# A change to a kernel

A Trainium2 kernel in Tile for eight cores. Each change is traced through the code before it is run; then its result is given, and at the end why.

## The inputs

From the reference program:

~~~python
kernel_name = 'mk_flamingo_gated_d1_seqx_r8_f94d82'
~~~

The reference program's inputs, by name, type and shape, before any split over the cores:

~~~text
x: bfloat16 [64, 128, 128]
ctx_1024: bfloat16 [64, 77, 128]
g_xattn: bfloat16 [1]
g_ffn: bfloat16 [1]
L0_xattn_Wk: bfloat16 [128, 128]
L0_xattn_Wq: bfloat16 [128, 128]
L0_xattn_Wv: bfloat16 [128, 128]
L0_ffn_sim_matrix: bfloat16 [128, 16]
L0_ffn_gates: bfloat16 [16]
L0_ffn_q_proj: bfloat16 [16, 128, 128]
L0_ffn_k_proj: bfloat16 [16, 128, 128]
L0_ffn_v_proj: bfloat16 [16, 128, 128]
L0_ffn_o_proj: bfloat16 [16, 128, 128]
~~~

## The kernel

This version passes the check below.

~~~python
import concourse.bass as bass
from concourse import mybir
from contextlib import ExitStack
from concourse.masks import make_identity
from concourse.libnrt import PhysicalAddress, logical_to_physical_core_id
from concourse.replica_groups import get_dma_mask_from_physical
BF = mybir.dt.bfloat16
F32 = mybir.dt.float32
ALU = mybir.AluOpType
ACTF = mybir.ActivationFunctionType
AX = mybir.AxisListType
ET = mybir.EngineType
NB = 8
C = 128
E = 16
EP = 8
CTX = 77
EPS = 1e-5
LN2 = 0.6931471805599453
RS = 1.0 / (128.0 ** 0.5)
GROUPS = [[0], [1, 2], [3, 4], [5, 6], [7]]
NG = len(GROUPS)
VIA_PE = (0, 1)
def input_shard_spec():
    ax = ("core_a", "core_b", "hbm")
    return {"x": (ax, None, None), "ctx_1024": (ax, None, None)}
def kernel(tc, ins, outs):
    nc = tc.nc
    out = outs[0]
    x, ctx = ins["x"], ins["ctx_1024"]
    V_, A_, P_ = nc.vector, nc.scalar, nc.gpsimd
    with ExitStack() as es:
        cp = es.enter_context(tc.sbuf_pool(name="const", bufs=1))
        sb = es.enter_context(tc.sbuf_pool(name="work", bufs=3))
        keep = es.enter_context(tc.sbuf_pool(name="keep", bufs=1))
        dr = es.enter_context(tc.tile_pool(name="dram", bufs=1, space=bass.MemoryType.DRAM))
        psm = es.enter_context(tc.psum_pool(name="psm", bufs=5))
        pbg = es.enter_context(tc.psum_pool(name="pbg", bufs=1))
        def small(shape, dt, name):
            return psm.tile(shape, dt, name=name, tag="sm")
        def const(shape, dt, name):
            return cp.tile(shape, dt, name=name)
        recv = [keep.tile([128, 8, len(gr) * C], BF, name=f"recv{p}") for p, gr in enumerate(GROUPS)]
        cc = es.enter_context(tc.collective(replica_groups=[list(range(8))], shared_outs=[r[:] for r in recv], sems=NG))
        xs0 = const([128, 1, C], BF, "xs0")
        xs1 = const([128, NB - 1, C], BF, "xs1")
        cx0 = const([CTX, 1, C], BF, "cx0")
        cx1 = const([CTX, NB - 1, C], BF, "cx1")
        wq = const([128, 128], BF, "wq")
        wk = const([128, 128], BF, "wk")
        wv = const([128, 128], BF, "wv")
        sim = const([64, 2, E], BF, "sim")
        gts = const([128, E], BF, "gts")
        gx = const([128, 1], BF, "gx")
        gf = const([128, 1], BF, "gf")
        wts = {n: [const([128, EP // 2, 2, 128], BF, f"W{n}{i}") for i in range(2)] for n in "qkvo"}
        def xs(b):
            return xs0[:, 0, :] if b == 0 else xs1[:, b - 1, :]
        def cx(b):
            return cx0[:, 0, :] if b == 0 else cx1[:, b - 1, :]
        def wt(n_, ep, j):
            return wts[n_][ep // 4][:, ep % 4, j, :]
        ident = const([128, 128], BF, "ident")
        ones = const([64, 64], F32, "ones")
        lb = const([128, 1], F32, "lb")
        lb12 = const([128, 1], F32, "lb12")
        Sel = const([128, 2, 2, 64], BF, "Sel")
        mv1 = const([128, NB, 2], F32, "mv1")
        rs1 = const([128, NB], F32, "rs1")
        xc = [keep.tile([128, C], F32, name=f"xc{b}") for b in range(NB)]
        rq = const([128, 6], F32, "rq")
        rqm = const([128, 2], F32, "rqm")
        wqc = const([128, 128], BF, "wqc")
        AT = const([128, 128], BF, "AT")
        vm6 = const([128, 6], F32, "vm6")
        vm = const([128, 2], F32, "vm")
        wvE = const([128, C + 1], BF, "wvE")
        sn = const([64, 2, E], BF, "sn")
        sg = const([128, E], F32, "sg")
        sq = const([64, 2, E], F32, "sq")
        rn = const([64, E], F32, "rn")
        tgx = const([128, 1], F32, "tgx")
        tgf = const([128, 1], F32, "tgf")
        xT, cT, G, V = {}, {}, {}, {}
        def stats1(lo, hi):
            for b in range(lo, hi):
                st = sb.tile([128, 6], F32, name=f"st1_{b}", tag="st1")
                V_.bn_stats(out=st[:], in_=xs(b))
                V_.bn_aggr(out=mv1[:, b, :], in_=st[:])
                P_.tensor_scalar(out=xc[b][:], in0=xs(b), scalar1=mv1[:, b, 0:1], scalar2=None, op0=ALU.subtract)
        def scale1(lo, hi):
            r = rs1[:, lo:hi]
            V_.tensor_scalar(out=r, in0=mv1[:, lo:hi, 1], scalar1=EPS, scalar2=128.0, op0=ALU.add, op1=ALU.mult)
            A_.activation(out=r, in_=r, func=ACTF.Ln)
            A_.activation(out=r, in_=r, func=ACTF.Exp, scale=-0.5)
        def tr_x(bs, name):
            ps = small([128, len(bs), 128], BF, "psX" + name)
            for i, b in enumerate(bs):
                nc.tensor.transpose(out=ps[:, i, :], in_=xs(b), identity=ident[:])
            t_ = const([128, len(bs), 128], BF, "xT" + name)
            A_.copy(out=t_[:], in_=ps[:])
            for i, b in enumerate(bs):
                xT[b] = t_[:, i, :]
        def tr_ctx(bs, name):
            ps = small([128, len(bs), CTX + 1], BF, "psC" + name)
            for i, b in enumerate(bs):
                nc.tensor.transpose(out=ps[:, i, 0:CTX], in_=cx(b), identity=ident[0:CTX, 0:CTX])
            t_ = const([128, len(bs), CTX], BF, "cT" + name)
            A_.copy(out=t_[:], in_=ps[:, :, 0:CTX])
            for i, b in enumerate(bs):
                cT[b] = t_[:, i, :]
            return t_
        def keys(t_, bs, lo, hi, name):
            n = hi - lo
            g = const([128, n, CTX], BF, "G" + name)
            ps = small([128, n, CTX], F32, f"psG{name}")
            nc.tensor.matmul(ps[:], lhsT=AT[:], rhs=t_[:, lo:hi, :], start=True, stop=True)
            A_.copy(out=g[:], in_=ps[:])
            for i in range(n):
                G[bs[lo + i]] = g[:, i, :]
        def values(bs, name):
            ps = small([CTX, len(bs), C + 1], F32, "psV" + name)
            for i, b in enumerate(bs):
                nc.tensor.matmul(ps[:, i, :], lhsT=cT[b], rhs=wvE[:], start=True, stop=True)
            v = const([CTX, len(bs), C + 1], BF, "V" + name)
            A_.mul(out=v[:], in_=ps[:], mul=tgx[0:CTX, 0:1])
            for i, b in enumerate(bs):
                V[b] = v[:, i, :]
        def tanh_tail(t_):
            V_.tensor_scalar(out=t_[:], in0=t_[:], scalar1=1.0, scalar2=None, op0=ALU.add)
            V_.reciprocal(out=t_[:], in_=t_[:])
            V_.tensor_scalar(out=t_[:], in0=t_[:], scalar1=-2.0, scalar2=1.0, op0=ALU.mult, op1=ALU.add)
        state = [dict() for _ in range(NG)]
        def front(p):
            d = state[p]
            bs = GROUPS[p]
            n = len(bs)
            b0 = bs[0]
            R = range(n)
            psS = small([128, n, CTX], F32, f"psS{p}")
            for i in R:
                nc.tensor.matmul(psS[:, i, :], lhsT=xT[bs[i]], rhs=G[bs[i]], start=True, stop=True)
            yield
            nb = sb.tile([128, n], F32, name=f"nb{p}", tag="nb")
            V_.tensor_reduce(out=nb[:], in_=psS[:], axis=AX.X, op=ALU.max, negate=True)
            V_.tensor_tensor(out=nb[:], in0=nb[:], in1=rs1[:, b0:b0 + n], op=ALU.mult)
            yield
            P = sb.tile([128, n, CTX], BF, name=f"P{p}", tag="P")
            al = sb.tile([128, n], F32, name=f"al{p}", tag="al")
            for i in R:
                A_.activation(out=P[:, i, :], in_=psS[:, i, :], func=ACTF.Exp, scale=rs1[:, b0 + i:b0 + i + 1], bias=nb[:, i:i + 1], accum_out=al[:, i:i + 1])
            yield
            psP = small([CTX, n, 128], BF, f"psP{p}")
            for i in R:
                nc.tensor.transpose(out=psP[:, i, :], in_=P[:, i, :], identity=ident[:])
            V_.reciprocal(out=al[:], in_=al[:])
            yield
            PT = sb.tile([CTX, n, 128], BF, name=f"PT{p}", tag="PT")
            A_.copy(out=PT[:], in_=psP[:])
            yield
            psAt = small([128, n, C + 1], F32, f"psAt{p}")
            for i in R:
                nc.tensor.matmul(psAt[:, i, :], lhsT=PT[:, i, :], rhs=V[bs[i]], start=True, stop=True)
            yield
            x1c = keep.tile([128, n, C], BF, name=f"x1c{p}")
            for i in R:
                V_.scalar_tensor_tensor(out=x1c[:, i, :], in0=psAt[:, i, 0:C], scalar=al[:, i:i + 1], in1=xc[bs[i]][:], op0=ALU.mult, op1=ALU.add)
            yield
            psH = small([128, 2, n, 128], BF, f"psH{p}")
            for i in R:
                for j in range(2):
                    for s in range(2):
                        nc.tensor.transpose(out=psH[64 * s:64 * s + 64, j, i, :], in_=x1c[:, i, :].rearrange("t (r j) -> t j r", j=2)[:, j, :], identity=ident[:], tile_position=(0, 64 * s))
            ssq = sb.tile([128, n], F32, name=f"ssq{p}", tag="ssq")
            junk = sb.tile([128, n, C], BF, name=f"junk{p}", tag="junk")
            for i in R:
                A_.activation(out=junk[:, i, :], in_=x1c[:, i, :], func=ACTF.Square, accum_out=ssq[:, i:i + 1])
            yield
            hT = sb.tile([128, 2, n, 128], BF, name=f"hT{p}", tag="hT")
            V_.tensor_copy(out=hT[:], in_=psH[:])
            yield
            r2 = keep.tile([128, 2, n], F32, name=f"r2{p}")
            V_.tensor_scalar(out=r2[:, 1, :], in0=ssq[:], scalar1=1.0 / C, scalar2=1e-24 / 128.0 * EPS, op0=ALU.mult, op1=ALU.max)
            V_.tensor_scalar(out=r2[:, 0, :], in0=ssq[:], scalar1=1.0 / C, scalar2=EPS, op0=ALU.mult, op1=ALU.add)
            psL = small([128, n, E], F32, f"psL{p}")
            for i in R:
                for j in range(2):
                    nc.tensor.matmul(psL[:, i, :], lhsT=hT[0:64, j, i, :], rhs=sn[:, j, :], start=j == 0, stop=j == 1)
            A_.activation(out=r2[:], in_=r2[:], func=ACTF.Ln, scale=2.0 ** 40)
            A_.activation(out=r2[:], in_=r2[:], func=ACTF.Exp, scale=-0.5, bias=lb[:, 0:1])
            yield
            L = sb.tile([128, n, E], F32, name=f"L{p}", tag="L")
            m8 = sb.tile([128, n, 8], F32, name=f"m8{p}", tag="m8")
            for i in R:
                V_.scalar_tensor_tensor(out=L[:, i, :], in0=psL[:, i, :], scalar=r2[:, 1, i:i + 1], in1=sg[:], op0=ALU.mult, op1=ALU.subtract)
            for i in R:
                V_.max(out=m8[:, i, :], in_=L[:, i, :])
            yield
            mp = sb.tile([128, n], F32, name=f"mp{p}", tag="mp")
            V_.tensor_scalar(out=mp[:], in0=m8[:, :, 0], scalar1=0.0, scalar2=None, op0=ALU.max)
            ex = sb.tile([128, n, E], F32, name=f"ex{p}", tag="ex")
            for i in R:
                V_.tensor_scalar(out=ex[:, i, :], in0=L[:, i, :], scalar1=0.0, scalar2=mp[:, i:i + 1], op0=ALU.max, op1=ALU.subtract)
            A_.activation(out=ex[:], in_=ex[:], func=ACTF.Exp)
            c4 = sb.tile([128, n], F32, name=f"c4{p}", tag="c4")
            V_.tensor_scalar(out=c4[:], in0=m8[:, :, 0], scalar1=0.0, scalar2=4.0, op0=ALU.is_gt, op1=ALU.mult)
            thr = sb.tile([128, n], F32, name=f"th{p}", tag="th")
            for i in R:
                V_.tensor_scalar(out=thr[:, i:i + 1], in0=c4[:, i:i + 1], scalar1=m8[:, i, 1:2], scalar2=1e-37, op0=ALU.add, op1=ALU.min)
            m1 = keep.tile([128, n], F32, name=f"m1_{p}")
            for i in R:
                V_.scalar_tensor_tensor(out=m1[:, i:i + 1], in0=psAt[:, i, C:C + 1], scalar=al[:, i:i + 1], in1=mv1[:, b0 + i, 0:1], op0=ALU.mult, op1=ALU.add)
            yield
            sw = sb.tile([128, n], F32, name=f"sw{p}", tag="sw")
            for i in R:
                V_.scalar_tensor_tensor(out=ex[:, i, :], in0=L[:, i, :], scalar=thr[:, i:i + 1], in1=ex[:, i, :], op0=ALU.is_ge, op1=ALU.mult, accum_out=sw[:, i:i + 1])
            V_.reciprocal(out=sw[:], in_=sw[:])
            yield
            if p in VIA_PE:
                wr = sb.tile([128, n, 8, 2, EP], BF, name=f"wr{p}", tag=f"wr{p}")
            else:
                wr = sb.tile([128, 2, EP, n], BF, name=f"wr{p}", tag="wr")
            for i in R:
                src = ex[:, i, :].rearrange("t (ep s) -> t s ep", s=2)
                dst = wr[:, :, :, i]
                if p in VIA_PE:
                    dst = wr[:, i]
                    src = src.unsqueeze(1).to_broadcast([128, 8, 2, EP])
                V_.tensor_scalar(out=dst, in0=src, scalar1=sw[:, i:i + 1], scalar2=r2[:, 0, i:i + 1], op0=ALU.mult, op1=ALU.mult)
            W = keep.tile([128, EP, n, 128], BF, name=f"W{p}")
            Z = sb.tile([128, EP, 2, n, 128], BF, name=f"Z{p}", tag="Z")
            d.update(W=W, r2=r2, Z=Z)
            def zmul(e0, e1):
                k = e1 - e0
                V_.tensor_tensor(out=Z[:, e0:e1].rearrange("q e j b t -> q e j (b t)"),
                                     in0=W[:, e0:e1].rearrange("q e b t -> q e (b t)").unsqueeze(2).to_broadcast([128, k, 2, n * 128]),
                                     in1=hT[:].rearrange("q j b t -> q j (b t)").unsqueeze(1).to_broadcast([128, k, 2, n * 128]), op=ALU.mult)
            if p in VIA_PE:
                psT = small([128, n, 128], BF, f"psT{p}")
                for i in R:
                    nc.tensor.transpose(out=psT[:, i, :], in_=wr[:, i].rearrange("t d s ep -> t (d s ep)"), identity=ident[:])
                yield
                wT = sb.tile([128, n, 128], BF, name=f"wT{p}", tag="wTp")
                V_.tensor_copy(out=wT[:], in_=psT[:])
                yield
                pw = [small([128, 2, n, 128], F32, f"psB{p}_{g_}") for g_ in range(4)]
                for i in range(2):
                    for g_ in range(4):
                        r_ = slice(32 * g_, 32 * g_ + 32)
                        nc.tensor.matmul(pw[g_][:, i], lhsT=Sel[r_, i], rhs=wT[r_], start=True, stop=True, tile_position=(32 * g_, 0))
                yield
                for g_ in range(4):
                    A_.copy(out=W[:, 2 * g_:2 * g_ + 2], in_=pw[g_][:])
                    zmul(2 * g_, 2 * g_ + 2)
                    yield
            else:
                psT = small([n * E, 128], BF, f"psT{p}")
                nc.tensor.transpose(out=psT[:], in_=wr[:].rearrange("t s ep b -> t (s ep b)"), identity=ident[:])
                yield
                wT = sb.tile([n * E, 128], BF, name=f"wT{p}", tag="wTd")
                V_.tensor_copy(out=wT[:], in_=psT[:])
                wd = dr.tile([n * E, 128], BF, name=f"wd{p}")
                nc.sync.dma_start(out=wd[:], in_=wT[:])
                for s in range(2):
                    nc.sync.dma_start(out=W[64 * s:64 * s + 64].rearrange("q e b t -> q (e b t)"),
                                      in_=wd[8 * n * s:8 * n * (s + 1), :].rearrange("r t -> (r t)").partition_broadcast(64))
                for _ in range(6):
                    yield
                for q in range(0, EP, 2):
                    zmul(q, q + 2)
                    yield
            x1r = keep.tile([128, n, C], F32, name=f"x1r{p}")
            for i in R:
                P_.tensor_scalar(out=x1r[:, i, :], in0=x1c[:, i, :], scalar1=m1[:, i:i + 1], scalar2=None, op0=ALU.add)
            d.update(x1r=x1r)
            yield
        def qkv(p):
            d = state[p]
            n = len(GROUPS[p])
            Z = d["Z"]
            psQK = pbg.tile([128, 2, n, 128], F32, name=f"psQK{p}", tag="qk")
            psV = pbg.tile([128, n, 128], F32, name=f"psVV{p}", tag="v")
            for ep in range(EP):
                for j in range(2):
                    f, l = ep + j == 0, ep == EP - 1 and j == 1
                    nc.tensor.matmul(psQK[:, 0], lhsT=wt("q", ep, j), rhs=Z[:, ep, j], start=f, stop=l, skip_group_check=True)
                    nc.tensor.matmul(psQK[:, 1], lhsT=wt("k", ep, j), rhs=Z[:, ep, j], start=False, stop=l, skip_group_check=True)
                    for i in range(n):
                        nc.tensor.matmul(psV[:, i, :], lhsT=Z[:, ep, j, i, :], rhs=wt("v", ep, j), start=f and i == 0, stop=l, skip_group_check=True)
                if ep < EP - 1:
                    yield
            qk = sb.tile([128, 2, n, 128], BF, name=f"qk{p}", tag="qk")
            v = sb.tile([128, n, 128], BF, name=f"v{p}", tag="vv")
            A_.copy(out=qk[:], in_=psQK[:])
            V_.tensor_copy(out=v[:], in_=psV[:])
            d.update(qk=qk, v=v)
            yield
        def attn(p):
            d = state[p]
            n = len(GROUPS[p])
            R = range(n)
            qk = d["qk"]
            psS = small([128, n, 128], F32, f"psS2{p}")
            for i in R:
                nc.tensor.matmul(psS[:, i, :], lhsT=qk[:, 0, i, :], rhs=qk[:, 1, i, :], start=True, stop=True)
            yield
            mx = sb.tile([128, n], F32, name=f"mx2{p}", tag="mx2")
            V_.tensor_reduce(out=mx[:], in_=psS[:], axis=AX.X, op=ALU.max, negate=True)
            V_.tensor_scalar(out=mx[:], in0=mx[:], scalar1=RS, scalar2=None, op0=ALU.mult)
            P = sb.tile([128, n, 128], BF, name=f"P2{p}", tag="P2")
            al2 = sb.tile([128, n], F32, name=f"al2{p}", tag="al2")
            for i in R:
                A_.activation(out=P[:, i, :], in_=psS[:, i, :], func=ACTF.Exp, scale=RS, bias=mx[:, i:i + 1], accum_out=al2[:, i:i + 1])
            yield
            psP = small([128, n, 128], BF, f"psP2{p}")
            for i in R:
                nc.tensor.transpose(out=psP[:, i, :], in_=P[:, i, :], identity=ident[:])
            PT = sb.tile([128, n, 128], BF, name=f"PT2{p}", tag="PT2")
            A_.copy(out=PT[:], in_=psP[:])
            yield
            psO = small([128, 2, n, 128], F32, f"psO{p}")
            for i in R:
                for j in range(2):
                    for s in range(2):
                        nc.tensor.matmul(psO[64 * s:64 * s + 64, j, i, :], lhsT=d["v"][:, i, :].rearrange("t (r j) -> t j r", j=2)[:, j, :], rhs=PT[:, i, :], start=True, stop=True, tile_position=(0, 64 * s))
            oT = sb.tile([128, 2, n, 128], BF, name=f"oT{p}", tag="oT")
            A_.copy(out=oT[:], in_=psO[:])
            V_.tensor_tensor(out=al2[:], in0=al2[:], in1=d["r2"][:, 0, :], op=ALU.mult)
            V_.reciprocal(out=al2[:], in_=al2[:])
            V_.tensor_scalar(out=al2[:], in0=al2[:], scalar1=tgf[:, 0:1], scalar2=None, op0=ALU.mult)
            yield
            Z2 = sb.tile([128, EP, 2, n, 128], BF, name=f"Z2{p}", tag="Z2")
            d.update(Z2=Z2, al2=al2)
            W = d["W"]
            for e0 in range(0, EP, 2):
                V_.tensor_tensor(out=Z2[:, e0:e0 + 2].rearrange("q e j b t -> q e j (b t)"),
                                 in0=W[:, e0:e0 + 2].rearrange("q e b t -> q e (b t)").unsqueeze(2).to_broadcast([128, 2, 2, n * 128]),
                                 in1=oT[:].rearrange("q j b t -> q j (b t)").unsqueeze(1).to_broadcast([128, 2, 2, n * 128]), op=ALU.mult)
                if e0 == EP // 2 - 2:
                    yield
            yield
        def oproj(p):
            d = state[p]
            n = len(GROUPS[p])
            ob = keep.tile([128, n, C], BF, name=f"ob{p}")
            ps = pbg.tile([128, n, 128], F32, name=f"psOo{p}", tag="o")
            for ep in range(EP):
                for j in range(2):
                    for i in range(n):
                        nc.tensor.matmul(ps[:, i, :], lhsT=d["Z2"][:, ep, j, i, :], rhs=wt("o", ep, j), start=ep + j + i == 0, stop=ep == EP - 1 and j == 1, skip_group_check=True)
                if ep % 4 == 3:
                    yield
            for i in range(n):
                V_.scalar_tensor_tensor(out=ob[:, i, :], in0=ps[:, i, :], scalar=d["al2"][:, i:i + 1], in1=d["x1r"][:, i, :], op0=ALU.mult, op1=ALU.add)
            d.update(ob=ob)
            yield
        entry = []
        def send(p):
            ob = state[p]["ob"]
            bs = GROUPS[p]
            for arm in tc.SwitchCoreId([ET.Pool, ET.SP], n=128):
                rank = arm.logical % 8
                home = arm.logical - rank
                if rank == 0:
                    if not entry:
                        cc.wait_entry_barrier(synchronizes=[r[:] for r in recv])
                    tot = 0
                    for r in range(1, 8):
                        m = get_dma_mask_from_physical(
                            logical_to_physical_core_id(home + r, arm.node_id_4), arm.pa.phys)
                        tot += bin(m).count("1")
                    nc.sync.dma_start(out=out[bs[0]:bs[0] + len(bs), :, :].rearrange("b t c -> t b c"), in_=ob[:])
                    cc.wait_inc(cc.sems[p], tot, acquire=[recv[p][:]])
                    for i, b in enumerate(bs):
                        nc.sync.dma_start(out=out.rearrange("(r b) t c -> b t r c", r=8)[b, :, 1:8, :], in_=recv[p][:, 1:8, i * C:(i + 1) * C])
                else:
                    dst = PhysicalAddress.from_phys(logical_to_physical_core_id(home, arm.node_id_4), node_id=arm.node_id_4)
                    m = get_dma_mask_from_physical(arm.pa.phys, dst.phys)
                    cc.remote_dma(recv[p][:, rank, :], ob[:].rearrange("t i c -> t (i c)"), remote_sem=cc.sems[p],
                                  pid=dst.pnc, routing_id=dst.rid, dma_engine_mask=m)
            entry.append(p)
        def run(main, *rest):
            for _ in main:
                for g_ in rest:
                    next(g_, None)
        def chain(*gs):
            for g_ in gs:
                for _ in g_:
                    yield
        def drain(*gs):
            for g_ in gs:
                for _ in g_:
                    pass
        F = [front(p) for p in range(NG)]
        f0 = lambda: next(F[0], None)
        f1 = lambda: next(F[1], None)
        B1 = list(range(1, NB))
        with tc.manual_schedule(engines={ET.PE, ET.DVE, ET.Activation, ET.Pool, ET.SP}):
            xr = x.rearrange("b t c -> t b c")
            cr = ctx.rearrange("b p c -> p b c")
            nc.sync.dma_start(out=wq[:], in_=ins["L0_xattn_Wq"][:, :])
            A_.dma_start(out=wk[:], in_=ins["L0_xattn_Wk"][:, :])
            A_.preload_act_table_set("natural_log_exp_and_others")
            make_identity(nc, ident[:])
            P_.dma_start(out=gx[:], in_=ins["g_xattn"][:].partition_broadcast(128))
            P_.dma_start(out=sim[:], in_=ins["L0_ffn_sim_matrix"].rearrange("(r j) e -> r j e", j=2))
            P_.dma_start(out=gts[:], in_=ins["L0_ffn_gates"][:].partition_broadcast(128))
            P_.dma_start(out=gf[:], in_=ins["g_ffn"][:].partition_broadcast(128))
            nc.sync.dma_start(out=cx0[:], in_=cr[:, 0:1, :])
            nc.sync.dma_start(out=xs0[:], in_=xr[:, 0:1, :])
            nc.sync.dma_start(out=wv[:], in_=ins["L0_xattn_Wv"][:, :])
            nc.sync.dma_start(out=cx1[:], in_=cr[:, 1:NB, :])
            nc.sync.dma_start(out=xs1[:], in_=xr[:, 1:NB, :])
            for grp in ((0, "qkv"), (1, "qkv"), (0, "o"), (1, "o")):
                for n_ in grp[1]:
                    src = ins[f"L0_ffn_{n_}_proj"].rearrange("e c h -> (e c h)").rearrange("(ep q f) -> q ep f", ep=EP, f=256)
                    nc.sync.dma_start(out=wts[n_][grp[0]][:].rearrange("q e j h -> q e (j h)"), in_=src[:, grp[0] * 4:grp[0] * 4 + 4, :])
            V_.memset(ones[:], 1.0)
            V_.memset(lb[:], 20.0 * LN2)
            V_.memset(lb12[:], 12.0 * LN2)
            V_.bn_stats(out=rq[:], in_=wq[:])
            V_.bn_aggr(out=rqm[:], in_=rq[:])
            V_.tensor_scalar(out=wqc[:], in0=wq[:], scalar1=rqm[:, 0:1], scalar2=None, op0=ALU.subtract)
            psA = small([128, 128], F32, "psA")
            nc.tensor.matmul(psA[:], lhsT=wk[:], rhs=wqc[:], start=True, stop=True)
            t0 = tr_ctx([0], "0")
            tr_x([0], "0")
            V_.tensor_copy(out=AT[:], in_=psA[:])
            stats1(0, 1)
            keys(t0, [0], 0, 1, "0")
            scale1(0, 1)
            f0()
            A_.activation(out=tgx[:], in_=gx[:], func=ACTF.Exp, scale=2.0)
            psW = small([128, 128], BF, "psW")
            nc.tensor.transpose(out=psW[:], in_=wv[:], identity=ident[:])
            V_.bn_stats(out=vm6[:], in_=psW[:])
            V_.bn_aggr(out=vm[:], in_=vm6[:])
            f0()
            f0()
            V_.tensor_scalar(out=wvE[:, 0:C], in0=psW[:], scalar1=vm[:, 0:1], scalar2=None, op0=ALU.subtract)
            V_.tensor_copy(out=wvE[:, C:C + 1], in_=vm[:, 0:1])
            tanh_tail(tgx)
            t1 = tr_ctx(B1, "1")
            values([0], "0")
            f0()
            V_.tensor_tensor(out=sq[:], in0=sim[:], in1=sim[:], op=ALU.mult)
            stats1(1, 3)
            f0()
            f0()
            tr_x([1, 2], "1")
            keys(t1, B1, 0, 2, "1")
            f0()
            scale1(1, 3)
            psN = small([64, E], F32, "psN")
            for j in range(2):
                nc.tensor.matmul(psN[:], lhsT=ones[:], rhs=sq[:, j, :], start=j == 0, stop=j == 1)
            V_.tensor_scalar(out=rn[:], in0=psN[:], scalar1=1e-24, scalar2=None, op0=ALU.max)
            A_.activation(out=rn[:], in_=rn[:], func=ACTF.Ln, scale=2.0 ** 24)
            A_.activation(out=rn[:], in_=rn[:], func=ACTF.Exp, scale=-0.5, bias=lb12[0:64, 0:1])
            f0()
            f0()
            V_.scalar_tensor_tensor(out=sn[:], in0=sim[:], scalar=RS, in1=rn[:].unsqueeze(1).to_broadcast([64, 2, E]), op0=ALU.mult, op1=ALU.mult)
            A_.activation(out=sg[:], in_=gts[:], func=ACTF.Exp, scale=-1.0)
            V_.tensor_scalar(out=sg[:], in0=sg[:], scalar1=1.0, scalar2=None, op0=ALU.add)
            V_.reciprocal(out=sg[:], in_=sg[:])
            f0()
            f1()
            values([1, 2], "1")
            P_.memset(Sel[:], 0.0)
            for g_ in range(4):
                s_ = Sel[32 * g_:32 * g_ + 32]
                P_.affine_select(out=s_, in_=s_, compare_op=ALU.not_equal, fill=1.0, base=-2 * g_,
                                 pattern=[[-1, 2], [-8, 2], [0, 64]], channel_multiplier=1)
            f0()
            f1()
            f0()
            f1()
            f0()
            f0()
            f1()
            f0()
            f1()
            f0()
            f1()
            f0()
            f1()
            drain(F[0])
        stats1(3, 5)
        scale1(3, 5)
        tr_x([3, 4], "2")
        keys(t1, B1, 2, 4, "2")
        values([3, 4], "2")
        run(F[1], F[2])
        drain(F[2])
        drain(qkv(0))
        stats1(5, NB)
        scale1(5, NB)
        tr_x([5, 6, 7], "3")
        keys(t1, B1, 4, 7, "3")
        values([5, 6], "3")
        values([7], "4")
        A_.activation(out=tgf[:], in_=gf[:], func=ACTF.Exp, scale=2.0)
        tanh_tail(tgf)
        run(F[3], F[4])
        drain(F[4])
        drain(attn(0))
        drain(qkv(1))
        drain(attn(1))
        drain(oproj(0))
        drain(qkv(2))
        drain(attn(2))
        drain(oproj(1))
        drain(qkv(3))
        send(0)
        send(1)
        drain(attn(3))
        drain(qkv(4))
        drain(oproj(2))
        send(2)
        drain(attn(4))
        drain(oproj(3))
        send(3)
        drain(oproj(4))
        send(4)
~~~

## The check

Each version is built for the chip and then run in the instruction-level simulator with its race detector on. The run must end, and the outputs must be finite and agree with the reference within bounds. A version can fail by a data race, a semaphore race, a deadlock, NaN or inf, wrong values, a read of memory that it has not written, or a refusal by the build. The simulator fills memory that was never written with NaN and refuses most reads of bytes that still belong to an earlier tile. Tile gives a tile its slot at its first write; tiles of one tag take their slots in the order in which the code first writes them, while other ready work may be reordered; a deadlock over slots is found when the kernel is built.

## Change 1, to the kernel above

~~~diff
--- before.py
+++ after.py
@@ -20,6 +20,10 @@
 RS = 1.0 / (128.0 ** 0.5)
 GROUPS = [[0], [1, 2], [3, 4], [5, 6], [7]]
 NG = len(GROUPS)
+DMA_ROUNDS = 7
+QKV0 = 17
+FSTART = {0: 0, 1: 5, 2: 9, 3: 15, 4: 21}
+SENDS = {}
 VIA_PE = (0, 1)
 def input_shard_spec():
     ax = ("core_a", "core_b", "hbm")
@@ -165,6 +169,7 @@
             x1c = keep.tile([128, n, C], BF, name=f"x1c{p}")
             for i in R:
                 V_.scalar_tensor_tensor(out=x1c[:, i, :], in0=psAt[:, i, 0:C], scalar=al[:, i:i + 1], in1=xc[bs[i]][:], op0=ALU.mult, op1=ALU.add)
+            m1 = keep.tile([128, n], F32, name=f"m1_{p}")
             yield
             psH = small([128, 2, n, 128], BF, f"psH{p}")
             for i in R:
@@ -175,9 +180,14 @@
             junk = sb.tile([128, n, C], BF, name=f"junk{p}", tag="junk")
             for i in R:
                 A_.activation(out=junk[:, i, :], in_=x1c[:, i, :], func=ACTF.Square, accum_out=ssq[:, i:i + 1])
+            for i in R:
+                A_.activation(out=m1[:, i:i + 1], in_=psAt[:, i, C:C + 1], func=ACTF.Identity, scale=al[:, i:i + 1], bias=mv1[:, b0 + i, 0:1])
             yield
             hT = sb.tile([128, 2, n, 128], BF, name=f"hT{p}", tag="hT")
-            V_.tensor_copy(out=hT[:], in_=psH[:])
+            if p == 0:
+                V_.tensor_copy(out=hT[:], in_=psH[:])
+            else:
+                A_.copy(out=hT[:], in_=psH[:])
             yield
             r2 = keep.tile([128, 2, n], F32, name=f"r2{p}")
             V_.tensor_scalar(out=r2[:, 1, :], in0=ssq[:], scalar1=1.0 / C, scalar2=1e-24 / 128.0 * EPS, op0=ALU.mult, op1=ALU.max)
@@ -203,13 +213,11 @@
                 V_.tensor_scalar(out=ex[:, i, :], in0=L[:, i, :], scalar1=0.0, scalar2=mp[:, i:i + 1], op0=ALU.max, op1=ALU.subtract)
             A_.activation(out=ex[:], in_=ex[:], func=ACTF.Exp)
             c4 = sb.tile([128, n], F32, name=f"c4{p}", tag="c4")
-            V_.tensor_scalar(out=c4[:], in0=m8[:, :, 0], scalar1=0.0, scalar2=4.0, op0=ALU.is_gt, op1=ALU.mult)
+            eng = V_ if p == 0 else P_
+            eng.tensor_scalar(out=c4[:], in0=m8[:, :, 0], scalar1=0.0, scalar2=4.0, op0=ALU.is_gt, op1=ALU.mult)
             thr = sb.tile([128, n], F32, name=f"th{p}", tag="th")
             for i in R:
-                V_.tensor_scalar(out=thr[:, i:i + 1], in0=c4[:, i:i + 1], scalar1=m8[:, i, 1:2], scalar2=1e-37, op0=ALU.add, op1=ALU.min)
-            m1 = keep.tile([128, n], F32, name=f"m1_{p}")
-            for i in R:
-                V_.scalar_tensor_tensor(out=m1[:, i:i + 1], in0=psAt[:, i, C:C + 1], scalar=al[:, i:i + 1], in1=mv1[:, b0 + i, 0:1], op0=ALU.mult, op1=ALU.add)
+                eng.tensor_scalar(out=thr[:, i:i + 1], in0=c4[:, i:i + 1], scalar1=m8[:, i, 1:2], scalar2=1e-37, op0=ALU.add, op1=ALU.min)
             yield
             sw = sb.tile([128, n], F32, name=f"sw{p}", tag="sw")
             for i in R:
@@ -230,9 +238,9 @@
             W = keep.tile([128, EP, n, 128], BF, name=f"W{p}")
             Z = sb.tile([128, EP, 2, n, 128], BF, name=f"Z{p}", tag="Z")
             d.update(W=W, r2=r2, Z=Z)
-            def zmul(e0, e1):
+            def zmul(e0, e1, eng=V_):
                 k = e1 - e0
-                V_.tensor_tensor(out=Z[:, e0:e1].rearrange("q e j b t -> q e j (b t)"),
+                eng.tensor_tensor(out=Z[:, e0:e1].rearrange("q e j b t -> q e j (b t)"),
                                      in0=W[:, e0:e1].rearrange("q e b t -> q e (b t)").unsqueeze(2).to_broadcast([128, k, 2, n * 128]),
                                      in1=hT[:].rearrange("q j b t -> q j (b t)").unsqueeze(1).to_broadcast([128, k, 2, n * 128]), op=ALU.mult)
             if p in VIA_PE:
@@ -243,13 +251,23 @@
                 wT = sb.tile([128, n, 128], BF, name=f"wT{p}", tag="wTp")
                 V_.tensor_copy(out=wT[:], in_=psT[:])
                 yield
-                pw = [small([128, 2, n, 128], F32, f"psB{p}_{g_}") for g_ in range(4)]
-                for i in range(2):
-                    for g_ in range(4):
-                        r_ = slice(32 * g_, 32 * g_ + 32)
-                        nc.tensor.matmul(pw[g_][:, i], lhsT=Sel[r_, i], rhs=wT[r_], start=True, stop=True, tile_position=(32 * g_, 0))
+                tags = ("qk", "v", "o", None) if p == 0 else ("o", None, None, "o")
+                pw = [None] * 4
+                def spread(gs):
+                    for g_ in gs:
+                        if tags[g_]:
+                            pw[g_] = pbg.tile([128, 2, n, 128], F32, name=f"psB{p}_{g_}", tag=tags[g_])
+                        else:
+                            pw[g_] = small([128, 2, n, 128], F32, f"psB{p}_{g_}")
+                    for i in range(2):
+                        for g_ in gs:
+                            r_ = slice(32 * g_, 32 * g_ + 32)
+                            nc.tensor.matmul(pw[g_][:, i], lhsT=Sel[r_, i], rhs=wT[r_], start=True, stop=True, tile_position=(32 * g_, 0))
+                spread(range(4) if p == 0 else range(3))
                 yield
                 for g_ in range(4):
+                    if g_ == 1 and p > 0:
+                        spread([3])
                     A_.copy(out=W[:, 2 * g_:2 * g_ + 2], in_=pw[g_][:])
                     zmul(2 * g_, 2 * g_ + 2)
                     yield
@@ -264,9 +282,10 @@
                 for s in range(2):
                     nc.sync.dma_start(out=W[64 * s:64 * s + 64].rearrange("q e b t -> q (e b t)"),
                                       in_=wd[8 * n * s:8 * n * (s + 1), :].rearrange("r t -> (r t)").partition_broadcast(64))
-                for _ in range(6):
+                for _ in range(DMA_ROUNDS):
                     yield
-                for q in range(0, EP, 2):
+                zmul(6, 8, P_)
+                for q in range(0, EP - 2, 2):
                     zmul(q, q + 2)
                     yield
             x1r = keep.tile([128, n, C], F32, name=f"x1r{p}")
@@ -291,7 +310,7 @@
                     yield
             qk = sb.tile([128, 2, n, 128], BF, name=f"qk{p}", tag="qk")
             v = sb.tile([128, n, 128], BF, name=f"v{p}", tag="vv")
-            A_.copy(out=qk[:], in_=psQK[:])
+            A_.mul(out=qk[:], in_=psQK[:], mul=RS ** 0.5)
             V_.tensor_copy(out=v[:], in_=psV[:])
             d.update(qk=qk, v=v)
             yield
@@ -306,11 +325,10 @@
             yield
             mx = sb.tile([128, n], F32, name=f"mx2{p}", tag="mx2")
             V_.tensor_reduce(out=mx[:], in_=psS[:], axis=AX.X, op=ALU.max, negate=True)
-            V_.tensor_scalar(out=mx[:], in0=mx[:], scalar1=RS, scalar2=None, op0=ALU.mult)
             P = sb.tile([128, n, 128], BF, name=f"P2{p}", tag="P2")
             al2 = sb.tile([128, n], F32, name=f"al2{p}", tag="al2")
             for i in R:
-                A_.activation(out=P[:, i, :], in_=psS[:, i, :], func=ACTF.Exp, scale=RS, bias=mx[:, i:i + 1], accum_out=al2[:, i:i + 1])
+                A_.activation(out=P[:, i, :], in_=psS[:, i, :], func=ACTF.Exp, bias=mx[:, i:i + 1], accum_out=al2[:, i:i + 1])
             yield
             psP = small([128, n, 128], BF, f"psP2{p}")
             for i in R:
@@ -325,20 +343,24 @@
                         nc.tensor.matmul(psO[64 * s:64 * s + 64, j, i, :], lhsT=d["v"][:, i, :].rearrange("t (r j) -> t j r", j=2)[:, j, :], rhs=PT[:, i, :], start=True, stop=True, tile_position=(0, 64 * s))
             oT = sb.tile([128, 2, n, 128], BF, name=f"oT{p}", tag="oT")
             A_.copy(out=oT[:], in_=psO[:])
-            V_.tensor_tensor(out=al2[:], in0=al2[:], in1=d["r2"][:, 0, :], op=ALU.mult)
+            P_.tensor_tensor(out=al2[:], in0=al2[:], in1=d["r2"][:, 0, :], op=ALU.mult)
             V_.reciprocal(out=al2[:], in_=al2[:])
-            V_.tensor_scalar(out=al2[:], in0=al2[:], scalar1=tgf[:, 0:1], scalar2=None, op0=ALU.mult)
+            P_.tensor_scalar(out=al2[:], in0=al2[:], scalar1=tgf[:, 0:1], scalar2=None, op0=ALU.mult)
             yield
             Z2 = sb.tile([128, EP, 2, n, 128], BF, name=f"Z2{p}", tag="Z2")
             d.update(Z2=Z2, al2=al2)
             W = d["W"]
-            for e0 in range(0, EP, 2):
-                V_.tensor_tensor(out=Z2[:, e0:e0 + 2].rearrange("q e j b t -> q e j (b t)"),
-                                 in0=W[:, e0:e0 + 2].rearrange("q e b t -> q e (b t)").unsqueeze(2).to_broadcast([128, 2, 2, n * 128]),
-                                 in1=oT[:].rearrange("q j b t -> q j (b t)").unsqueeze(1).to_broadcast([128, 2, 2, n * 128]), op=ALU.mult)
-                if e0 == EP // 2 - 2:
-                    yield
-            yield
+            pool = p in (1, 2)
+            def z2mul(e0, e1, eng):
+                k = e1 - e0
+                eng.tensor_tensor(out=Z2[:, e0:e1].rearrange("q e j b t -> q e j (b t)"),
+                                  in0=W[:, e0:e1].rearrange("q e b t -> q e (b t)").unsqueeze(2).to_broadcast([128, k, 2, n * 128]),
+                                  in1=oT[:].rearrange("q j b t -> q j (b t)").unsqueeze(1).to_broadcast([128, k, 2, n * 128]), op=ALU.mult)
+            if pool:
+                z2mul(6, 8, P_)
+            for e0 in range(0, EP - 2 * pool, 2):
+                z2mul(e0, e0 + 2, V_)
+                yield
         def oproj(p):
             d = state[p]
             n = len(GROUPS[p])
@@ -354,10 +376,20 @@
                 V_.scalar_tensor_tensor(out=ob[:, i, :], in0=ps[:, i, :], scalar=d["al2"][:, i:i + 1], in1=d["x1r"][:, i, :], op0=ALU.mult, op1=ALU.add)
             d.update(ob=ob)
             yield
-        entry = []
         def send(p):
             ob = state[p]["ob"]
+            for arm in tc.SwitchCoreId([ET.Pool], n=128):
+                rank = arm.logical % 8
+                home = arm.logical - rank
+                if rank:
+                    dst = PhysicalAddress.from_phys(logical_to_physical_core_id(home, arm.node_id_4), node_id=arm.node_id_4)
+                    m = get_dma_mask_from_physical(arm.pa.phys, dst.phys)
+                    cc.remote_dma(recv[p][:, rank, :], ob[:].rearrange("t i c -> t (i c)"), remote_sem=cc.sems[p],
+                                  pid=dst.pnc, routing_id=dst.rid, dma_engine_mask=m)
+        entry = []
+        def store(p):
             bs = GROUPS[p]
+            ob = state[p]["ob"]
             for arm in tc.SwitchCoreId([ET.Pool, ET.SP], n=128):
                 rank = arm.logical % 8
                 home = arm.logical - rank
@@ -373,11 +405,6 @@
                     cc.wait_inc(cc.sems[p], tot, acquire=[recv[p][:]])
                     for i, b in enumerate(bs):
                         nc.sync.dma_start(out=out.rearrange("(r b) t c -> b t r c", r=8)[b, :, 1:8, :], in_=recv[p][:, 1:8, i * C:(i + 1) * C])
-                else:
-                    dst = PhysicalAddress.from_phys(logical_to_physical_core_id(home, arm.node_id_4), node_id=arm.node_id_4)
-                    m = get_dma_mask_from_physical(arm.pa.phys, dst.phys)
-                    cc.remote_dma(recv[p][:, rank, :], ob[:].rearrange("t i c -> t (i c)"), remote_sem=cc.sems[p],
-                                  pid=dst.pnc, routing_id=dst.rid, dma_engine_mask=m)
             entry.append(p)
         def run(main, *rest):
             for _ in main:
@@ -392,8 +419,6 @@
                 for _ in g_:
                     pass
         F = [front(p) for p in range(NG)]
-        f0 = lambda: next(F[0], None)
-        f1 = lambda: next(F[1], None)
         B1 = list(range(1, NB))
         with tc.manual_schedule(engines={ET.PE, ET.DVE, ET.Activation, ET.Pool, ET.SP}):
             xr = x.rearrange("b t c -> t b c")
@@ -429,96 +454,120 @@
             stats1(0, 1)
             keys(t0, [0], 0, 1, "0")
             scale1(0, 1)
-            f0()
-            A_.activation(out=tgx[:], in_=gx[:], func=ACTF.Exp, scale=2.0)
-            psW = small([128, 128], BF, "psW")
-            nc.tensor.transpose(out=psW[:], in_=wv[:], identity=ident[:])
-            V_.bn_stats(out=vm6[:], in_=psW[:])
-            V_.bn_aggr(out=vm[:], in_=vm6[:])
-            f0()
-            f0()
-            V_.tensor_scalar(out=wvE[:, 0:C], in0=psW[:], scalar1=vm[:, 0:1], scalar2=None, op0=ALU.subtract)
-            V_.tensor_copy(out=wvE[:, C:C + 1], in_=vm[:, 0:1])
-            tanh_tail(tgx)
-            t1 = tr_ctx(B1, "1")
-            values([0], "0")
-            f0()
-            V_.tensor_tensor(out=sq[:], in0=sim[:], in1=sim[:], op=ALU.mult)
-            stats1(1, 3)
-            f0()
-            f0()
-            tr_x([1, 2], "1")
-            keys(t1, B1, 0, 2, "1")
-            f0()
-            scale1(1, 3)
-            psN = small([64, E], F32, "psN")
-            for j in range(2):
-                nc.tensor.matmul(psN[:], lhsT=ones[:], rhs=sq[:, j, :], start=j == 0, stop=j == 1)
-            V_.tensor_scalar(out=rn[:], in0=psN[:], scalar1=1e-24, scalar2=None, op0=ALU.max)
-            A_.activation(out=rn[:], in_=rn[:], func=ACTF.Ln, scale=2.0 ** 24)
-            A_.activation(out=rn[:], in_=rn[:], func=ACTF.Exp, scale=-0.5, bias=lb12[0:64, 0:1])
-            f0()
-            f0()
-            V_.scalar_tensor_tensor(out=sn[:], in0=sim[:], scalar=RS, in1=rn[:].unsqueeze(1).to_broadcast([64, 2, E]), op0=ALU.mult, op1=ALU.mult)
-            A_.activation(out=sg[:], in_=gts[:], func=ACTF.Exp, scale=-1.0)
-            V_.tensor_scalar(out=sg[:], in0=sg[:], scalar1=1.0, scalar2=None, op0=ALU.add)
-            V_.reciprocal(out=sg[:], in_=sg[:])
-            f0()
-            f1()
-            values([1, 2], "1")
-            P_.memset(Sel[:], 0.0)
-            for g_ in range(4):
-                s_ = Sel[32 * g_:32 * g_ + 32]
-                P_.affine_select(out=s_, in_=s_, compare_op=ALU.not_equal, fill=1.0, base=-2 * g_,
-                                 pattern=[[-1, 2], [-8, 2], [0, 64]], channel_multiplier=1)
-            f0()
-            f1()
-            f0()
-            f1()
-            f0()
-            f0()
-            f1()
-            f0()
-            f1()
-            f0()
-            f1()
-            f0()
-            f1()
-            drain(F[0])
-        stats1(3, 5)
-        scale1(3, 5)
-        tr_x([3, 4], "2")
-        keys(t1, B1, 2, 4, "2")
-        values([3, 4], "2")
-        run(F[1], F[2])
-        drain(F[2])
-        drain(qkv(0))
-        stats1(5, NB)
-        scale1(5, NB)
-        tr_x([5, 6, 7], "3")
-        keys(t1, B1, 4, 7, "3")
-        values([5, 6], "3")
-        values([7], "4")
-        A_.activation(out=tgf[:], in_=gf[:], func=ACTF.Exp, scale=2.0)
-        tanh_tail(tgf)
-        run(F[3], F[4])
-        drain(F[4])
-        drain(attn(0))
-        drain(qkv(1))
-        drain(attn(1))
-        drain(oproj(0))
-        drain(qkv(2))
-        drain(attn(2))
-        drain(oproj(1))
-        drain(qkv(3))
-        send(0)
-        send(1)
-        drain(attn(3))
-        drain(qkv(4))
-        drain(oproj(2))
-        send(2)
-        drain(attn(4))
-        drain(oproj(3))
-        send(3)
-        drain(oproj(4))
-        send(4)
+            hooks = {}
+            def at(r):
+                def deco(f):
+                    hooks.setdefault(r, []).append(f)
+                    return f
+                return deco
+            @at(1)
+            def _():
+                A_.activation(out=tgx[:], in_=gx[:], func=ACTF.Exp, scale=2.0)
+                psW = small([128, 128], BF, "psW")
+                nc.tensor.transpose(out=psW[:], in_=wv[:], identity=ident[:])
+                V_.bn_stats(out=vm6[:], in_=psW[:])
+                V_.bn_aggr(out=vm[:], in_=vm6[:])
+                hooks["psW"] = psW
+            @at(3)
+            def _():
+                psW = hooks["psW"]
+                V_.tensor_scalar(out=wvE[:, 0:C], in0=psW[:], scalar1=vm[:, 0:1], scalar2=None, op0=ALU.subtract)
+                V_.tensor_copy(out=wvE[:, C:C + 1], in_=vm[:, 0:1])
+                tanh_tail(tgx)
+                values([0], "0")
+            @at(4)
+            def _():
+                hooks["t1"] = tr_ctx(B1, "1")
+                V_.tensor_tensor(out=sq[:], in0=sim[:], in1=sim[:], op=ALU.mult)
+                stats1(1, 2)
+            @at(5)
+            def _():
+                tr_x([1, 2], "1")
+                stats1(2, 3)
+                keys(hooks["t1"], B1, 0, 2, "1")
+            @at(6)
+            def _():
+                scale1(1, 3)
+                psN = small([64, E], F32, "psN")
+                for j in range(2):
+                    nc.tensor.matmul(psN[:], lhsT=ones[:], rhs=sq[:, j, :], start=j == 0, stop=j == 1)
+                V_.tensor_scalar(out=rn[:], in0=psN[:], scalar1=1e-24, scalar2=None, op0=ALU.max)
+            @at(8)
+            def _():
+                A_.activation(out=rn[:], in_=rn[:], func=ACTF.Ln, scale=2.0 ** 24)
+                A_.activation(out=rn[:], in_=rn[:], func=ACTF.Exp, scale=-0.5, bias=lb12[0:64, 0:1])
+                V_.scalar_tensor_tensor(out=sn[:], in0=sim[:], scalar=RS, in1=rn[:].unsqueeze(1).to_broadcast([64, 2, E]), op0=ALU.mult, op1=ALU.mult)
+                A_.activation(out=sg[:], in_=gts[:], func=ACTF.Exp, scale=-1.0)
+            @at(9)
+            def _():
+                V_.tensor_scalar(out=sg[:], in0=sg[:], scalar1=1.0, scalar2=None, op0=ALU.add)
+                V_.reciprocal(out=sg[:], in_=sg[:])
+                values([1, 2], "1")
+                P_.memset(Sel[:], 0.0)
+                for g_ in range(4):
+                    s_ = Sel[32 * g_:32 * g_ + 32]
+                    P_.affine_select(out=s_, in_=s_, compare_op=ALU.not_equal, fill=1.0, base=-2 * g_,
+                                     pattern=[[-1, 2], [-8, 2], [0, 64]], channel_multiplier=1)
+            @at(8)
+            def _():
+                tr_x([3, 4], "2")
+                keys(hooks["t1"], B1, 2, 4, "2")
+                stats1(3, 4)
+            @at(11)
+            def _():
+                stats1(4, 5)
+                scale1(3, 5)
+            @at(13)
+            def _():
+                values([3, 4], "2")
+            @at(14)
+            def _():
+                tr_x([5, 6, 7], "3")
+                stats1(5, 6)
+            @at(15)
+            def _():
+                keys(hooks["t1"], B1, 4, 7, "3")
+                stats1(6, 7)
+            @at(17)
+            def _():
+                stats1(7, 8)
+                scale1(5, 8)
+                values([5, 6], "3")
+                values([7], "4")
+            @at(20)
+            def _():
+                A_.activation(out=tgf[:], in_=gf[:], func=ACTF.Exp, scale=2.0)
+                tanh_tail(tgf)
+            mains = chain(qkv(0), qkv(1), qkv(2), oproj(0), qkv(3), qkv(4), oproj(1), oproj(2), oproj(3))
+            A = {}
+            done_main = False
+            r = 0
+            while not done_main:
+                if r >= QKV0:
+                    done_main = next(mains, 1) == 1
+                for f in hooks.get(r, []):
+                    f()
+                for p in range(NG):
+                    if p not in A and "v" in state[p]:
+                        A[p] = attn(p)
+                    elif p in A:
+                        next(A[p], None)
+                for p in range(NG):
+                    if r >= FSTART[p]:
+                        next(F[p], None)
+                if r in SENDS:
+                    for p in SENDS[r]:
+                        send(p)
+                r += 1
+            for p in range(NG):
+                drain(A[p])
+            for p in range(4):
+                if not any(p in v for v in SENDS.values()):
+                    send(p)
+            store(0)
+            store(1)
+            store(2)
+            drain(oproj(4))
+            send(4)
+            store(3)
+            store(4)
~~~

### Trace

1. The diff, hunk by hunk.
- Constants: `DMA_ROUNDS = 7`, `QKV0 = 17`, `FSTART`, empty `SENDS`.
- `front`: `m1` moves to ACT (Identity) beside the Square. The `hT` copy goes to ACT for p>0. `c4` and `thr` go to Pool for p>0.
- `zmul` takes an engine. The DMA path gives `zmul(6, 8)` to Pool.
- PE path: the `psB` tiles take the pbg tags `qk`, `v`, `o`, or else `sm`.
- `qkv`: `qk` is scaled by RS ** 0.5. `attn` drops its own RS.
- `attn`: two `al2` operations go to Pool. `Z2` is made in pairs, one of them on Pool for p=1,2.
- `send` is split into `send` and `store`.
- Driver: the hand-placed `f0()`/`f1()` calls and the free-scheduled tail become one round loop with hooks, all inside `tc.manual_schedule` over PE, DVE, Activation, Pool and SP.

2. New operands. `c4`, `thr`, `m8`, `Z`, `W`, `hT`, `Z2`, `oT`, `al2`, `r2` and `tgf` are all SBUF tiles, so the Pool operations touch no PSUM, which the Trainium skill's PSUM page forbids to GpSimd. `psAt` and `psH` are read by ACT, which may read PSUM. The `m1` activation computes al*psAt + mv1, the old formula. (RS ** 0.5)² = RS, so the logits carry the same scale. These close.

3. Step numbers of `front`, counted by yields: 1 psS, 2 nb, 3 P, 4 psP, 5 PT, 6 psAt, 7 x1c, 8 psH/ssq/m1, 9 hT, 10 psL, 11 L, 12 ex/thr, 13 sw, 14 psT, 15 wT, 16 `spread`, 17 to 20 the four copies and zmuls, 21 x1r. For the DMA path: 15 holds the DMAs and the first of seven yields, 16 to 21 are empty, 22 to 24 are zmuls, 25 is x1r. `F[p]` runs step k at round FSTART[p] + k - 1. Within a round the order is mains, hooks, attn, fronts.

4. Is Z written before `qkv` reads it? F[0] runs step 17 at round 16, which writes ep 0 and 1. `qkv(0)` reads ep 0 at round 17, ep 1 at round 18, ep 2 at round 19 (written at round 17), and ep 6 at round 23 (written at round 19). It takes eight rounds, 17 to 24. `qkv(1)` starts at round 25; F[1] step 20 is at round 24. `qkv(2)` starts at round 33; F[2] steps 22 to 24 are rounds 30 to 32. `qkv(3)` starts at round 44 against F[3] step 24 at round 38. `qkv(4)` starts at round 52 against round 44. All close.

5. The pbg tags have one slot each (`bufs=1`). F[0] step 16, round 15, runs `spread(range(4))` with `tags = ("qk", "v", "o", None)`: `pw[0]` is in `qk`, `pw[1]` in `v`, `pw[2]` in `o`, `pw[3]` in `sm`. Their readers are `A_.copy(out=W[:, 2 * g_:2 * g_ + 2], in_=pw[g_][:])` at round 16 for g_=0, round 17 for g_=1, round 18 for g_=2, round 19 for g_=3.

6. Round 17 satisfies `if r >= QKV0`, so `next(mains, 1)` runs first. `qkv(0)` writes `psQK` (tag `qk`); `pw[0]` was read at round 16, so that slot comes free. It then writes `psV` (tag `v`). That slot belongs to `pw[1]`, whose copy is step 18, emitted later in the same round, in the fronts. Can the PE matmul simply wait for that ACT copy?

7. Between the two stand the hooks of round 17: `values([5, 6], "3")` and `values([7], "4")`. Each emits PE matmuls into an `sm` tile and then `A_.mul(out=v[:], in_=ps[:], ...)`. PE order under `manual_schedule`: psQK, psV, then the matmuls of `values`. ACT order: `scale1(5, 8)`, the muls of `values`, then the copy of `pw[1]`.
- The psV matmul waits for slot `v`, released only after the copy of `pw[1]`.
- That copy stands in the ACT queue behind the mul of `values`.
- The mul waits for the matmuls of `values`.
- Those stand in the PE queue behind psV.

This is a cycle. `tc.manual_schedule` makes PE and Activation keep the order of the code, so neither engine steps round it. The inputs of `values` (`cT`, `wvE`) are ready and offer no way out. A strictly code-order allocator does no better, since the release of `pw[1]` comes after the request of `psV`.

8. Is the count of step 5 right? Round 0 runs step 1, so round 17 runs step 18. The loop body in step 17 is g_=0 and in step 18 is g_=1. Tag `v` is index 1. The count holds. For p=1, `("o", None, None, "o")`: `pw[0]` in `o` is written at round 20, after psB0_2 was copied at round 18. `pw[3]` is written at round 22, after `pw[0]` was copied at round 21. `oproj(0)` takes `o` at round 41, long after the copy of `pw[3]` at round 24. These close.

9. The hooks' other data. `rs1` for blocks 1 and 2: `scale1(1, 3)` at hook 6, read by F[1] step 2 at round 6 after the hooks. This closes. For blocks 3 and 4: F[2] starts at round 9, so step 2, `in1=rs1[:, b0:b0 + n]` with columns 3:5, is at round 10. `scale1(3, 5)` is in `@at(11)`. The read comes one round before the write. The same happens to F[3]: step 2 at round 16 reads columns 5:7, while `scale1(5, 8)` is at round 17. F[4] step 2 at round 22 is fine. So `nb` for groups 2 and 3 would multiply never-written columns. `rs1` as a tile already has its slot from columns 0:1, so this shows when the program runs, not over a slot.

10. Remaining moved reads. `G` for 3 and 4 is at hook 8, before round 9. `V` for 3 and 4 is at hook 13, before F[2] step 6 at round 14. `V` for 5 and 6 is at hook 17, before F[3] step 6 at round 20. `sn` at hook 8 precedes step 10 at round 9; `sg` at hook 9 precedes step 11 at round 10. `Sel` at hook 9 precedes round 15. `tgf` at hook 20 precedes the first attn at round 24. These close.

11. `send` and `store`. `SENDS` is empty, so sends 0 to 3 follow the loop and send 4 follows `oproj(4)`. Senders use only `ob`, written by `oproj(0)` at round 43 and `oproj(3)` at round 68. The rank-0 arm keeps the barrier on first entry and one wait per `cc.sems[p]`. No increment changes.

12. Weighing. Two faults stand: the PE/ACT cycle over slot `v` at round 17, and the early reads of `rs1` at rounds 10 and 16. The cycle follows from the queue orders on every schedule, and a slot deadlock is found when the kernel is built, before any value is read in the simulator. The unwritten `rs1` columns would fail the run only if the build went through. The forecast is a deadlock over the `v` bank between `psV` of `qkv(0)` and `psB0_1`, with the uninitialised read as the second candidate.

Verdict before the run: it deadlocks (chance of passing: 2 in 100).

### Result

The version deadlocked.

~~~text
concourse.bass_interp.DeadlockException: Deadlock detected!
Tile psVV0_523 (needed by I-526, InstMatmult from kernel.py::308) is waiting for a slot of tag 'v' of pool 'pbg' (bufs=1); all of that tag's slots are held by psB0_1_467.
If the tiles on a line above must be live at the same time, raise bufs= for their tag or give some of them another tag.
Core 0, ins I-527, InstMatmult from kernel.py::305 deadlocked waiting for instruction I-526, InstMatmult from kernel.py::308 to start in instruction I-527
Core 0, ins I-528, InstMatmult from kernel.py::306 deadlocked waiting for instruction I-527, InstMatmult from kernel.py::305 to start in instruction I-528
Core 0, ins I-529, InstMatmult from kernel.py::308 deadlocked waiting for instruction I-526, InstMatmult from kernel.py::308 to start in instruction I-529
Core 0, ins I-529, InstMatmult from kernel.py::308 deadlocked waiting for instruction I-528, InstMatmult from kernel.py::306 to start in instruction I-529
Core 0, ins I-538, InstMatmult from kernel.py::128 deadlocked waiting for instruction I-529, InstMatmult from kernel.py::308 to start in instruction I-538
Core 0, ins I-539, InstMatmult from kernel.py::128 deadlocked waiting for instruction I-538, InstMatmult from kernel.py::128 to start in instruction I-539
Core 0, ins I-541, InstActivation from kernel.py::130 deadlocked waiting for instruction I-538, InstMatmult from kernel.py::128 to complete in instruction I-541
Core 0, ins I-541, InstActivation from kernel.py::130 deadlocked waiting for instruction I-539, InstMatmult from kernel.py::128 to complete in instruction I-541
Core 0, ins I-543, InstMatmult from kernel.py::128 deadlocked waiting for instruction I-538, InstMatmult from kernel.py::128 to start in instruction I-543
Core 0, ins I-543, InstMatmult from kernel.py::128 deadlocked waiting for instruction I-539, InstMatmult from concourse/kernel
~~~

## Trying a fix

Step 7 found this cycle: psVV0_523 waits for tag 'v', held by psB0_1_467; I-538/I-539 at line 128 and I-541 at line 130 are its `values` links. QKV0 = 18 requests psV after that copy. Step 9's late `scale1` hooks move to rounds 10 and 16.

~~~diff
--- before.py
+++ after.py
@@ -22,5 +22,5 @@
 NG = len(GROUPS)
 DMA_ROUNDS = 7
-QKV0 = 17
+QKV0 = 18
 FSTART = {0: 0, 1: 5, 2: 9, 3: 15, 4: 21}
 SENDS = {}
@@ -514,5 +514,5 @@
                 keys(hooks["t1"], B1, 2, 4, "2")
                 stats1(3, 4)
-            @at(11)
+            @at(10)
             def _():
                 stats1(4, 5)
@@ -529,5 +529,5 @@
                 keys(hooks["t1"], B1, 4, 7, "3")
                 stats1(6, 7)
-            @at(17)
+            @at(16)
             def _():
                 stats1(7, 8)
~~~

The copy of `psB0_1` is emitted in round 17, before `psV` in round 18. Both `scale1` calls now precede their readers. At most five `sm` tiles are live, at round 22. `al2` of group 4 asks one round before `oproj(1)` frees a slot, but that DVE read needs nothing later from ACT. The residual risk is `send` emitted ahead of the entry barrier in `store`; a pass is likelier. Chance of passing: 76 in 100.

The patched version passed the check.

The pass confirms the patched version: the cycle is gone, and `send` ahead of the barrier in `store` is accepted. It was not run on a chip. The patch cures both the cycle and the late `scale1` calls. Every generator in `mains` starts a round later. By the code, `@at(16)` alone would also seem to break the cycle; no run tested a hunk alone. No further place shows.

## Why change 1 failed

The rule comes from the queue orders in the code: a request for a one-slot tag may come before the holder's last read in code order, but not when that read, or work ahead of it in its engine's queue, waits for something that the blocked engine has queued behind the request. Before the change all four `psB` tiles used tag `sm`, so only `psVV` tiles used tag `v`.

For `rs1` the rule is that a read is not made to wait for a write emitted after it.

On a chip. The build stops while the instructions are being ordered, so no program exists and nothing reaches a chip.

The trace in hindsight. Step 7 decided it, resting on the rounds counted in steps 3 and 5; both recount correctly.

One slip, in step 10: "the first attn at round 24". `A[p] = attn(p)` only creates the generator at round 24; the `elif` first advances it at round 25, so the order after hook 20 still holds.

The build stopped before step 9 could be tested, and no run shows its fault alone. It holds by the code: both reads of `rs1` come one round before their writes. The patched version lacks it, since `@at(10)` and `@at(16)` put `scale1` ahead of those fronts.

To carry over. When a scratch tile borrows a one-slot tag in a hand-ordered schedule, find its last reader and check that it is emitted before the next tile of that tag, or at least that neither it nor any work ahead of it in the reader's queue waits for something that the blocked engine has queued behind the request.
